# A change to a kernel

A Trainium2 kernel in raw Bass. Each change is traced through the code before it is run; then its result is given, and at the end why.

## The inputs

The reference program's inputs, by name, type and shape:

~~~text
L0_attn_x: float32 [2, 2048, 256]
L0_attn_w_attn: float32 [256, 768]
L0_attn_w_proj: float32 [256, 256]
L0_attn_lambda_q1: float32 [8]
L0_attn_lambda_q2: float32 [8]
L0_attn_lambda_k1: float32 [8]
L0_attn_lambda_k2: float32 [8]
L0_attn_gamma: float32 [16]
L0_ffn_gate_w: float32 [8, 256]
L0_ffn_beta: float32 [8]
L0_ffn_gate_proj_w: float32 [8, 256, 512]
L0_ffn_up_proj_w: float32 [8, 256, 512]
L0_ffn_down_proj_w: float32 [8, 512, 256]
L0_ffn_shared_gate_w: float32 [1, 256, 512]
L0_ffn_shared_up_w: float32 [1, 256, 512]
L0_ffn_shared_down_w: float32 [1, 512, 256]
L1_attn_in_proj_w: float32 [1024, 256]
L1_attn_conv_w: float32 [512, 1, 4]
L1_attn_conv_b: float32 [512]
L1_attn_x_proj_w: float32 [48, 512]
L1_attn_dt_proj_w: float32 [512, 16]
L1_attn_dt_proj_b: float32 [512]
L1_attn_A_log: float32 [512, 16]
L1_attn_D_skip: float32 [512]
L1_attn_out_proj_w: float32 [256, 512]
L1_ffn_k0: bool [512, 1024]
L1_ffn_k1: bool [1024, 1024]
L1_ffn_k2: bool [1024, 256]
L1_ffn_s0: float32 []
L1_ffn_s1: float32 []
L1_ffn_s2: float32 []
~~~

## The kernel

This version passes the check below. Parts that the changes do not touch are left out, as marked.

~~~python
import numpy as np
import concourse.bass as bass
from concourse import mybir
from contextlib import ExitStack
F32 = mybir.dt.float32
BF16 = mybir.dt.bfloat16
F16 = mybir.dt.float16
U32 = mybir.dt.uint32
U8 = mybir.dt.uint8
ACT = mybir.ActivationFunctionType
ALU = mybir.AluOpType
AX = mybir.AxisListType
P = 128
BATCH, T, D = 2, 2048, 256
N = BATCH * T
BLK = 512
NBLK = N // BLK
BPB = T // BLK
# ... lines 19 to 21 left out
HEADS, HD = 16, 8
VD = 2 * HD
# ... lines 24 to 26 left out
CREDIT = 1
LAMBDA_INIT = 0.2
NEG = -1e30
ST_T = T // P
NH = BATCH * HEADS
VW = 32
OC = VD + 1
DI = 512
CT = DI // P
NS = 16
# ... lines 37 to 43 left out
REG = N + P
RT = (2 * N + E * (P - 1)) // P + 1
# ... lines 46 to 48 left out
def credited(ctx, nc, sems, name):
    sems.append(ctx.enter_context(nc.semaphore(name)))
    return sems[-1]
class Chain:
    def __init__(self, eng, sem, per_turn=0):
        self.eng, self.sem, self.per, self.n, self.base = eng, sem, per_turn, 0, 0
    def turn(self, base):
        self.base, self.n = base, 0
    def mark(self, ins):
        ins.then_inc(self.sem, 1)
        self.n += 1
    def wait(self):
        self.eng.wait_ge(self.sem, self.base + self.n + CREDIT)
    def after(self, ins):
        self.mark(ins)
        self.wait()
    def end(self):
        assert self.n == self.per, (self.n, self.per)
def phase_norm_qkv(nc, io, keep, dram):
    with ExitStack() as ctx:
        sb = lambda name, shape, dt=F32: ctx.enter_context(nc.sbuf_tensor(name, shape, dt))
        ps = lambda name, shape, dt=F32: ctx.enter_context(nc.psum_tensor(name, shape, dt))
        sems = []
        sem = lambda name: credited(ctx, nc, sems, name)
# ... lines 73 to 88 left out
        before = sb("before", [P, P])
# ... lines 90 to 113 left out
        count = sb("count", [P, E])
# ... lines 115 to 144 left out
        scattered = ctx.enter_context(nc.semaphore("a_scattered"))
# ... lines 146 to 167 left out
        block = ctx.enter_context(nc.Block())
# ... lines 169 to 172 left out
        def _(sp):
            for s in sems:
# ... lines 175 to 178 left out
            sp.dma_start(beta[:], io["beta"].partition_broadcast(P)).then_inc(gate_in, 16)
# ... lines 180 to 183 left out
            def load(b):
                sp.wait_ge(xn_ready, b + CREDIT)
                sp.dma_start(x[:], x_blk[b]).then_inc(x_in, 16)
            def store(n, f):
# ... lines 188 to 190 left out
                rows = dram["q" if f < 2 else "k"]
# ... lines 192 to 208 left out
            for e in range(E):
                row = sp.value_load(tail[0:1, e:e + 1], min_val=e * REG, max_val=e * REG + N)
                sp.dma_start(dram["rows"][bass.ds(row, P), :], zeros[:]).then_inc(tail_out, 16)
# ... lines 212 to 218 left out
        def _(pool):
            c = Chain(pool, pchain)
            c.after(pool.memset(keep["ident"][:], 0.0))
            c.after(pool.affine_select(out=keep["ident"][:], in_=keep["ident"][:], compare_op=ALU.not_equal, fill=1.0,
                                       base=0, pattern=[[-1, P]], channel_multiplier=1))
            c.mark(pool.iota(iota_u[:, 0:E], pattern=[[1, E]], base=0, channel_multiplier=0))
            c.mark(pool.iota(iota_u[:, E:E + NT], pattern=[[P, NT]], base=0, channel_multiplier=0))
            c.mark(pool.iota(iota_u[:, E + NT:], pattern=[[1, RT]], base=0, channel_multiplier=0))
            c.wait()
            pool.tensor_copy(iota_f[:], iota_u[:]).then_inc(iota_ready, 1)
            c.mark(pool.memset(zeros[:], 0.0))
            c.mark(pool.memset(before[:], 1.0))
            c.after(pool.memset(ones[:], 1.0))
            pool.affine_select(out=before[:], in_=before[:], compare_op=ALU.is_gt, fill=0.0, base=0,
                               pattern=[[1, P]], channel_multiplier=-1).then_inc(consts, 1)
            for n in range(NBLK):
                pool.wait_ge(slot_ready, n + 1 + CREDIT)
                for k in range(2):
                    for j in range(TPB):
                        pool.indirect_dma_start(dram["rows"], bass.IndirectOffsetOnAxis(slot[n % 2][:, k, j:j + 1], 0),
                                                xn[n % 2][:, j, :], None).then_inc(scattered, 16)
                pool.wait_ge(scattered, 16 * 2 * TPB * (n + 1))
        @block.vector
        def _(dve):
            c = Chain(dve, dchain)
            def statistics(n):
# ... lines 245 to 247 left out
                c.wait()
# ... lines 249 to 251 left out
                c.wait()
                dve.tensor_scalar(rstd[:], mv[:, :, 1], EPS, None, ALU.add).then_inc(stats_ready, 1)
# ... lines 254 to 263 left out
            def choose(n):
# ... lines 265 to 270 left out
                c.wait()
# ... lines 272 to 274 left out
                c.wait()
# ... lines 276 to 280 left out
                c.wait()
# ... lines 282 to 300 left out
            def place_rows(n):
# ... lines 302 to 308 left out
                c.wait()
# ... lines 310 to 326 left out
            def tables():
# ... lines 328 to 332 left out
                c.wait()
# ... lines 334 to 346 left out
                c.wait()
# ... lines 348 to 355 left out
                c.wait()
# ... lines 357 to 388 left out
        def _(act):
# ... lines 390 to 457 left out
        def _(pe):
# ... lines 459 to 543 left out
def phase_experts(nc, io, keep, dram):
    with ExitStack() as ctx:
        sb = lambda name, shape, dt=F32: ctx.enter_context(nc.sbuf_tensor(name, shape, dt))
        ps = lambda name, shape, dt=F32: ctx.enter_context(nc.psum_tensor(name, shape, dt))
# ... lines 548 to 553 stand in the diff
        h = sb("h", [P, 2, M])
        hT = sb("hT", [P, 2, MT, P])
        y = sb("y", [P, 2, D])
# ... lines 557 to 563 left out
        xT_ready = sem("m_xT_ready")
        gu_done, sg_ready, h_ready = sem("m_gu_done"), sem("m_sg_ready"), sem("m_h_ready")
# ... lines 566 to 571 stand in the diff
            for i in range(first, lo):
                step(i, i % 2)
            with eng.Fori(0, (hi - lo) // 2) as j:
                for s in range(2):
                    step(2 * j + lo + s, s)
            for i in range(hi, last + 1):
                step(i, i % 2)
        def known(i, lo, hi=RT):
            return not isinstance(i, int) or lo <= i < hi
        def at(table, i):
            return table[:, i:i + 1] if isinstance(i, int) else table[:, bass.ds(i, 1)]
        def half(i, s):
# ... lines 584 to 590 stand in the diff
                if known(i, 2):
                    sp.wait_ge(x_turned, i - 1 + CREDIT)
                sp.dma_start(x[:, s], dram["rows"][bass.ds(row, P), :]).then_inc(x_in[s], 16)
            def store(i, s):
                sp.wait_ge(y_ready, i + 1 + CREDIT)
                rows = slice(N + i * P, N + (i + 1) * P) if isinstance(i, int) else bass.ds(i * P + N, P)
                sp.dma_start(dram["y"][rows, :], y[:, s]).then_inc(y_out[s], 16)
            def step(i, s):
                if known(i + 1, 0):
# ... lines 600 to 608 stand in the diff
                if known(i, 0):
                    act.wait_ge(gu_done, i + 1 + CREDIT)
                    if known(i, 2):
                        act.wait_ge(h_ready, i - 1 + CREDIT)
                    act.activation(sg[:, s], psG[:, s], ACT.Silu).then_inc(sg_ready, 1)
                if known(i - 1, 0):
                    act.wait_ge(h_turned, i + CREDIT)
                    if known(i - 1, 2):
                        act.wait_ge(d_done, i - 2 + CREDIT)
                    act.copy(hT[:, 1 - s].rearrange("p m t -> p (m t)"), psH[:, 1 - s].rearrange("p m t -> p (m t)"))\
                       .then_inc(hT_ready, 1)
            steps(act, step, 0, RT)
        @block.vector
        def _(dve):
            def step(i, s):
                if known(i + 1, 0):
                    dve.wait_ge(x_turned, i + 2 + CREDIT)
                    if known(i + 1, 2):
                        dve.wait_ge(gu_done, i + CREDIT)
                    dve.tensor_copy(xT[:, 1 - s], psX[:]).then_inc(xT_ready, 1)
                if known(i, 0):
                    dve.wait_ge(sg_ready, i + 1 + CREDIT)
                    if known(i, 2):
                        dve.wait_ge(h_turned, i - 1 + CREDIT)
                    dve.tensor_tensor(h[:, s], sg[:, s], psU[:, s], ALU.mult).then_inc(h_ready, 1)
                if known(i - 2, 0):
                    dve.wait_ge(d_done, i - 1 + CREDIT)
# ... lines 636 to 641 stand in the diff
            pe.wait_ge(keep["moe_w"], 16 * 3 * E)
            def turn_x(i, s):
                pe.wait_ge(x_in[s], 16 * half(i, s) + 16 + CREDIT)
                if known(i, 1):
                    pe.wait_ge(xT_ready, i + CREDIT)
                for k in range(KD):
                    ins = pe.transpose(psX[:, k], x[:, s, k * P:(k + 1) * P], keep["ident"][:])
                ins.then_inc(x_turned, 1)
            def step(i, s):
                if known(i, 0):
                    e = pe.value_load(at(keep["table"][0:1, 0], i), min_val=0, max_val=E - 1)
                    pe.wait_ge(xT_ready, i + 1 + CREDIT)
                    if known(i, 2):
                        pe.wait_ge(h_ready, i - 1 + CREDIT)
                    for w, dst in ((keep["wg"], psG), (keep["wu"], psU)):
                        for k in range(KD):
                            ins = pe.matmul(dst[:, s], xT[:, s, k], w[:, bass.ds(e, 1), k].rearrange("p o m -> p (o m)"),
                                            start=(k == 0), stop=(k == KD - 1))
                    ins.then_inc(gu_done, 1)
                if known(i + 1, 0):
                    turn_x(i + 1, 1 - s)
                if known(i - 2, 0):
                    e = pe.value_load(at(keep["table"][0:1, 0], i - 2), min_val=0, max_val=E - 1)
                    pe.wait_ge(hT_ready, i - 1 + CREDIT)
                    if known(i - 2, 1):
                        pe.wait_ge(y_ready, i - 2 + CREDIT)
                    for m in range(MT):
                        ins = pe.matmul(psY[:], hT[:, s, m], keep["wd"][:, bass.ds(e, 1), m].rearrange("p o d -> p (o d)"),
                                        start=(m == 0), stop=(m == MT - 1))
                    ins.then_inc(d_done, 1)
                if known(i - 1, 0):
                    pe.wait_ge(h_ready, i + CREDIT)
                    if known(i - 1, 2):
                        pe.wait_ge(hT_ready, i - 2 + CREDIT)
                    for m in range(MT):
                        ins = pe.transpose(psH[:, 1 - s, m], h[:, 1 - s, m * P:(m + 1) * P], keep["ident"][:])
                    ins.then_inc(h_turned, 1)
            steps(pe, step, -1, RT + 1)
# ... lines 680 to 693 left out
def later_loads(io, keep):
# ... lines 695 to 707 left out
    for i in range(2):
        for p in range(CT // 2):
            rows = slice(DI + p * 2 * P + i * P, DI + p * 2 * P + (i + 1) * P)
# ... lines 711 to 717 left out
    for n, name in enumerate(("conv_b", "dt_b", "D_skip")):
        for c in range(CT):
            got.append((keep["vec"][:, n, c:c + 1], io[name][c * P:(c + 1) * P].unsqueeze(1)))
    for n, name in enumerate(("s0", "s1", "s2")):
        got.append((keep["scal"][:, n:n + 1], io[name].partition_broadcast(P)))
    for g in range(P // VD):
        got.append((keep["gamma"][g * VD:(g + 1) * VD, :], io["gamma"].unsqueeze(1)))
    return got
def phase_attention(nc, io, keep, dram):
    with ExitStack() as ctx:
        sb = lambda name, shape, dt=F32: ctx.enter_context(nc.sbuf_tensor(name, shape, dt))
        ps = lambda name, shape, dt=F32: ctx.enter_context(nc.psum_tensor(name, shape, dt))
        sems = []
        sem = lambda name: credited(ctx, nc, sems, name)
        STEPS, ITEMS = score_steps(), max_items()
# ... lines 733 to 735 left out
        RING = 4
# ... lines 737 to 743 left out
        LAST = [max(k for k, s in enumerate(STEPS) if s[0] == c) for c in range(BPB)]
        DIAG = [k for k, (c, st, off, first) in enumerate(STEPS) if st >= TPB * c]
        MIX = 3
        GATHER, MIX_AT = TPB * 3 + 1, TPB * 6 + 1
        HALF = P // 2
# ... lines 749 to 756 stand in the diff
        nmax = sb("nmax", [P, 2 * ST_T])
# ... lines 758 to 766 stand in the diff
        rl = sb("rl", [P, ST_T])
        o1 = sb("o1", [P, ST_T, VD])
        o2 = sb("o2", [P, ST_T, VD])
        mix_x = [sb(f"mix_x{s}", [P, D]) for s in range(MIX)]
        mix_f = [sb(f"mix_f{s}", [P, D]) for s in range(MIX)]
# ... lines 772 to 793 stand in the diff
        prob_masked = sem("b_prob_masked")
        pv_done = sem("b_pv_done")
        ov_ready = sem("b_ov_ready")
        ring_full = sem("b_ring_full")
# ... lines 798 to 805 left out
        post_done = sem("b_post_done")
        mix_in = [sem(f"b_mix_in{s}") for s in range(MIX)]
        gathered = [ctx.enter_context(nc.semaphore(f"b_gathered{s}")) for s in range(2)]
        mix_step = sem("b_mix_step")
        mix_out = sem("b_mix_out")
        block = ctx.enter_context(nc.Block())
        q_rows = dram["q"].rearrange("b n x d t -> (b n) x d t")
        k_rows = dram["k"].rearrange("b n x d t -> (b n) x d t")
        v_rows = keep["v"][:].rearrange("p b h s d -> p (b h) s d")
        o_rows = keep["o"]
        def place_items():
            spans = [2 * (BLK - off) + 110 for c, st, off, first in STEPS]
            costs = [sum(w for i, ch, w in parts) + 100 for a, parts, masked in ITEMS]
            late, early, done = [[] for _ in STEPS], [[] for _ in STEPS], 0
            for x, cost in enumerate(costs):
# ... lines 821 to 825 left out
                (late if at >= 0 else early)[k].append(x)
            return late, early
# ... lines 828 to 832 left out
        def fills_at(g):
# ... lines 834 to 841 left out
            for m in (n - 1, n):
                for c in range(BPB):
                    if 0 <= m < NH and NSTEP * m + LAST[c] + FOLD == g:
                        got.append(("fold", m, c))
            return got
        FILLS = [fills_at(g) for g in range(END)]
        PLACE = {fill: at for at, fill in enumerate(START + [x for fills in FILLS for x in fills])}
        def freed(eng, fill):
            at = PLACE[fill]
# ... lines 851 to 856 left out
                    if 0 <= m < NH and NSTEP * m + LAST[c] + lag == g]
        @block.sync
# ... lines 859 to 867 stand in the diff
                    sp.wait_ge(scores_done, NSTEP * (n - RING + 1) + CREDIT)
                for a in range(2):
                    row, lo = 2 * n + a, HALF * a
                    sp.dma_start(qslab[u][lo:lo + 3 * HD, :], q_rows[row, 0].unsqueeze(0).to_broadcast([3, HD, T]))\
                      .then_inc(slab_in[u], 16)
                    sp.dma_start(qslab[u][lo + 3 * HD:lo + 5 * HD, :], q_rows[row, 1].unsqueeze(0).to_broadcast([2, HD, T]))\
                      .then_inc(slab_in[u], 16)
                    sp.dma_start(qslab[u][lo + 5 * HD:lo + 6 * HD, :], q_rows[row, 2]).then_inc(slab_in[u], 16)
                    for at, count in ((0, 3), (3, 2), (5, 1)):
                        sp.dma_start(kslab[u][lo + at * HD:lo + (at + count) * HD, :],
                                     k_rows[row, 0:count].rearrange("x d t -> (x d) t")).then_inc(slab_in[u], 16)
            def maxima(n):
                sp.wait_ge(mpart_ready, n + 1 + CREDIT)
                for a in range(2):
                    for x in range(3):
                        row = HALF * a + KM + x
                        sp.dma_start(qslab[n % RING][row:row + 1, :].rearrange("o (i t) -> o i t", t=P),
                                     mpart[a * ST_T:(a + 1) * ST_T, x, :]).then_inc(mrow_in, 16)
            tile_rows = lambda t, n: t[n * P:(n + 1) * P, :]
            def mix_load(n):
# ... lines 888 to 890 left out
                sp.dma_start(mix_f[n % MIX][:], tile_rows(dram["y"], n)).then_inc(mix_in[n % MIX], 16)
            def mix_store(n):
                sp.wait_ge(mix_step, 4 * (n + 1) + CREDIT)
                sp.dma_start(tile_rows(dram["xf"], n), mix_x[n % MIX][:]).then_inc(mix_out, 16)
                sp.wait_ge(mix_out, 16 * n + 16 + CREDIT)
            later = later_loads(io, keep)
# ... lines 897 to 904 stand in the diff
            for n in range(2, NH):
                load(n)
# ... lines 907 to 913 left out
            for n in range(NH - 3, NH):
                mix_store(n)
# ... lines 916 to 940 stand in the diff
                    pool.wait_ge(pv_done, NSTEP * (n - 1) + CREDIT)
                pool.tensor_copy(vaug[n % 2][:, :, 0:VD], v_rows[:, n]).then_inc(v_ready, 1)
# ... lines 943 to 954 left out
            def mask(n, k):
# ... lines 956 to 959 left out
                pool.affine_select(out=region, in_=region, compare_op=ALU.is_ge, fill=0.0, base=BLK * c + off - P * st,
                                   pattern=[[0, 2], [1, w]], channel_multiplier=-1).then_inc(prob_masked, 1)
            def combine(n):
                pool.wait_ge(rs_ready, n + 1 + CREDIT)
                pool.wait_ge(post_done, n + CREDIT)
                pool.tensor_tensor(o1[:], o[:, n % 2, :, 0, 0:VD], rs[:, :, 0:1].to_broadcast([P, ST_T, VD]), ALU.mult)\
                    .then_inc(pchain, 1)
                pool.tensor_tensor(o2[:], o[:, n % 2, :, 1, 0:VD], rl[:].unsqueeze(2).to_broadcast([P, ST_T, VD]),
                                   ALU.mult).then_inc(pchain, 1)
                pool.wait_ge(pchain, 2 * n + 2 + CREDIT)
                pool.tensor_tensor(o_rows[:, n], o1[:], o2[:], ALU.subtract).then_inc(post_done, 1)
            def gather(n):
                if n >= 2:
                    pool.wait_ge(mix_step, 4 * (n - 1) + CREDIT)
                for x in range(2):
                    at = x * TPB + n % TPB
                    pool.indirect_dma_start(routed[n % 2][:, x, :], None, dram["y"],
                                            bass.IndirectOffsetOnAxis(keep["yslot"][:, n // TPB, at:at + 1], 0))\
                        .then_inc(gathered[n % 2], 16)
            def mix(n, step):
                x, f, g = mix_x[n % MIX], mix_f[n % MIX], routed[n % 2]
                if step == 0:
                    pool.wait_ge(mix_in[n % MIX], 32 * (n // MIX + 1) + CREDIT)
                    pool.wait_ge(mix_step, 4 * n + CREDIT)
                    pool.tensor_tensor(mix_s[:], x[:], f[:], ALU.add).then_inc(mix_step, 1)
                elif step == 1:
                    pool.wait_ge(gathered[n % 2], 32 * (n // 2 + 1))
                    c = keep["c"][:, n // TPB].rearrange("p (x j) -> p x j", x=2)[:, :, n % TPB:n % TPB + 1]
                    pool.tensor_tensor(mix_w[:], g[:], c.to_broadcast([P, 2, D]), ALU.mult).then_inc(mix_step, 1)
                elif step == 2:
                    pool.wait_ge(mix_step, 4 * n + 2 + CREDIT)
                    pool.tensor_tensor(mix_s[:], mix_s[:], mix_w[:, 0], ALU.add).then_inc(mix_step, 1)
                else:
                    pool.wait_ge(mix_step, 4 * n + 3 + CREDIT)
                    pool.tensor_tensor(x[:], mix_s[:], mix_w[:, 1], ALU.add).then_inc(mix_step, 1)
# ... lines 995 to 997 left out
            for g in range(END):
# ... lines 999 to 1009 left out
                for m, c in sums_at(g, POST):
                    if c == BPB - 1:
# ... lines 1012 to 1019 stand in the diff
                if g >= BUFS:
                    act.wait_ge(pv_done, g - BUFS + 1 + CREDIT)
                act.activation(prob[g % BUFS][:, :, off:BLK], psS[g % 2][:, :, off:BLK], ACT.Exp).then_inc(prob_ready, 1)
            def copy_sum(n, c):
                act.wait_ge(pv_done, NSTEP * n + LAST[c] + 1 + CREDIT)
                act.copy(ov[c % 2][:], psV[:]).then_inc(ov_ready, 1)
            def copy_fold(n, c):
                at = PLACE[("fold", n, c)]
                act.wait_ge(ring_full, at + 1 + CREDIT)
                if n >= 2:
                    act.wait_ge(post_done, n - 1 + CREDIT)
                act.copy(o[:, n % 2, TPB * c:TPB * c + TPB].rearrange("p i a d -> p (i a d)"),
                         psR[at % BANKS][:, 0:TPB * 2 * OC]).then_inc(ring_free[at % BANKS], 1)
            def copy_max(n):
                at = PLACE[("turn", n, 0)]
                act.wait_ge(ring_full, at + 1 + CREDIT)
                act.wait_ge(mpart_ready, n + CREDIT)
                act.copy(mT[:], psR[at % BANKS][0:2 * ST_T, 0:P]).then_inc(ring_free[at % BANKS], 1)
            copy_max(0)
            for g in range(END):
                if g < TOTAL:
                    exponentials(g)
                for kind, n, c in FILLS[g]:
                    if kind == "fold":
                        copy_fold(n, c)
                    if kind == "turn":
                        copy_max(n)
                for n, c in sums_at(g, LAG):
                    copy_sum(n, c)
# ... lines 1049 to 1061 stand in the diff
                if u == 0:
# ... lines 1063 to 1069 stand in the diff
                count, lo = len(parts), BPB * i + ch
                at = PLACE[("max", n, x)]
                if x == 0 and n:
                    dve.wait_ge(nmax_ready, n + CREDIT)
                dve.wait_ge(ring_full, at + 1 + CREDIT)
                dve.tensor_reduce(pmax[:, a].rearrange("p i c -> p (i c)")[:, lo:lo + (count - 1) * NEXT + 1:NEXT],
                                  psR[at % BANKS][:, 0:count * w].rearrange("p (n w) -> p n w", w=w), AX.X, ALU.max)\
                   .then_inc(ring_free[at % BANKS], 1)
            def whole_max(n):
# ... lines 1079 to 1082 left out
                dve.tensor_reduce(nmax[:], pmax[:].rearrange("p a i c -> p (a i) c"), AX.X, ALU.max, negate=True)\
                   .then_inc(nmax_ready, 1)
            def weights(n):
                freed(dve, ("fold", n, BPB - 1))
# ... lines 1087 to 1089 left out
                dve.tensor_scalar(rl[:], rs[:, :, 1], lam[:, 1:2], None, ALU.mult).then_inc(rs_ready, 1)
# ... lines 1091 to 1097 left out
            for g in range(END):
                fills(FILLS[g])
                for n, c in sums_at(g, POST):
                    if c == BPB - 1:
# ... lines 1102 to 1108 stand in the diff
                    pe.wait_ge(ring_free[at % BANKS], at // BANKS + CREDIT)
                return psR[at % BANKS]
            def max_products(n, x):
                a, parts, masked = ITEMS[x]
                u, rows = n % RING, slice(HALF * a, HALF * a + KM)
                dst = take(("max", n, x))
                if x == 0:
                    pe.wait_ge(slab_in[u], 192 * (n // RING + 1) + CREDIT)
                for m, (i, ch, w) in enumerate(parts):
                    ins = pe.matmul(dst[:, m * w:(m + 1) * w], qslab[u][rows, i * P:(i + 1) * P],
                                    kslab[u][rows, ch * BLK:ch * BLK + w], start=(m == 0), stop=True,
# ... lines 1120 to 1122 left out
            def max_mask(n, x):
# ... lines 1124 to 1128 left out
                rows = slice(HALF * a, HALF * a + HALF)
                for part in range(2):
                    ins = pe.matmul(dst[:, :, w - P:w], ident_b[rows, part],
                                    mask_q[rows, part].unsqueeze(1).to_broadcast([HALF, len(parts), P]),
                                    start=False, stop=(part == 1), skip_group_check=True)
# ... lines 1134 to 1138 left out
            def fold_sum(n, c):
                pe.wait_ge(ov_ready, BPB * n + c + 1 + CREDIT)
                dst = take(("fold", n, c))
                for i in range(TPB):
                    ins = pe.matmul(dst[:, i * 2 * OC:(i + 1) * 2 * OC], ov[c % 2][:, i * P:(i + 1) * P],
# ... lines 1144 to 1154 left out
            def scores(g, order):
# ... lines 1156 to 1162 left out
                for a in order:
                    rows = slice(HALF * a, HALF * a + KS)
# ... lines 1165 to 1167 left out
            def value_products(g):
# ... lines 1169 to 1176 left out
                for a in range(2):
                    lo = (2 * a + st % 2) * VW
# ... lines 1179 to 1196 left out
def phase_project(nc, io, keep, dram):
    with ExitStack() as ctx:
        sb = lambda name, shape, dt=F32: ctx.enter_context(nc.sbuf_tensor(name, shape, dt))
        ps = lambda name, shape, dt=F32: ctx.enter_context(nc.psum_tensor(name, shape, dt))
        sems = []
        sem = lambda name: credited(ctx, nc, sems, name)
# ... lines 1203 to 1258 left out
        block = ctx.enter_context(nc.Block())
# ... lines 1260 to 1275 left out
        rows = lambda t, n: t[n * BLK:(n + 1) * BLK, :].rearrange("(j p) d -> p j d", p=P)
        @block.sync
        def _(sp):
            for s in sems + [keep["x_in"], keep["x1_in"]]:
                sp.sem_inc(s, CREDIT)
            def load(n):
                if n >= XF:
                    sp.wait_ge(x1_ready, n - XF + 1 + CREDIT)
                sp.dma_start(xf[n % XF][:], rows(dram["xf"], n)).then_inc(xf_in[n % XF], 16)
            for n in range(XF):
                load(n)
            for n in range(NBLK):
                sp.wait_ge(x1_ready, n + 1 + CREDIT)
                sp.dma_start(rows(dram["x1"], n), x1[n % 2][:]).then_inc(x1_out[n % 2], 16)
                if n + XF < NBLK:
                    load(n + XF)
                if n == 1:
                    sp.wait_ge(x1_out[0], 16 + CREDIT)
                    sp.dma_start(keep["x1"][:], rows(dram["x1"], 0)).then_inc(keep["x1_in"], 16)
                if n == 2:
                    sp.wait_ge(xnT_out[0], 16 + CREDIT)
                    sp.dma_start(keep["xT"][:], dram["xn2T"][:, :, 0:BLK].rearrange("k p t -> p k t"))\
                      .then_inc(keep["x_in"], 16)
            for s in range(2):
                sp.wait_ge(x1_out[s], 16 * (NBLK // 2) + CREDIT)
                sp.wait_ge(xnT_out[s], 16 * (NBLK // 2) + CREDIT)
        @block.gpsimd
        def _(pool):
            for n in range(NBLK):
                pool.wait_ge(ss_ready, n + CREDIT)
                ob = heads_of(n)
                pool.tensor_tensor(sq[:], ob, ob, ALU.mult).then_inc(sq_ready, 1)
        @block.scalar
        def _(act):
# ... lines 1310 to 1341 left out
            act.activation(a_exp[:], keep["a_log"][:], ACT.Exp).then_inc(a_exp_ready, 1)
            for x in range(4):
                copy_weight(x)
            for c in range(CT):
                for half in range(2):
                    rows = slice(P // 2 * half, P // 2 * (half + 1))
# ... lines 1348 to 1366 left out
        def _(dve):
            def head_squares(n):
                dve.wait_ge(sq_ready, n + 1 + CREDIT)
                dve.tensor_reduce(ss[:], sq[:], AX.X, ALU.add).then_inc(ss_ready, 1)
                dve.wait_ge(ss_ready, n + 1 + CREDIT)
                dve.tensor_scalar(var[:], ss[:], 1.0 / VD, EPS, ALU.mult, ALU.add).then_inc(var_ready, 1)
# ... lines 1373 to 1384 left out
            def residual(n):
# ... lines 1386 to 1390 left out
                dve.tensor_tensor(x1[n % 2][:], psO[n % 2][:], xf[n % XF][:], ALU.add).then_inc(x1_ready, 1)
# ... lines 1392 to 1402 left out
                dve.tensor_scalar(vare[:], mv[:, :, 1], EPS, None, ALU.add).then_inc(vare_ready, 1)
# ... lines 1404 to 1414 left out
            dve.tensor_scalar(wps[:], wp[:], gamma[:, 0:1], 1.0 - LAMBDA_INIT, ALU.mult, ALU.mult).then_inc(w_ready, 1)
# ... lines 1416 to 1422 left out
            dve.tensor_tensor(fac[:, 1:2], fac[:, 0:1], scal[:, 2:3], ALU.mult).then_inc(fac_ready, 1)
# ... lines 1424 to 1430 left out
            dve.tensor_scalar(keep["w0"][:], kd[:], sgn[:, 0:1], None, ALU.mult).then_inc(wchain, 1)
# ... lines 1432 to 1439 left out
        def _(pe):
            def turn_weight(x):
# ... lines 1442 to 1444 left out
                for m, raw in enumerate(parts):
                    rows = raw.shape[0]
# ... lines 1447 to 1486 left out
def phase_state_space(nc, io, keep, dram, out):
    with ExitStack() as ctx:
        sb = lambda name, shape, dt=F32: ctx.enter_context(nc.sbuf_tensor(name, shape, dt))
        ps = lambda name, shape, dt=F32: ctx.enter_context(nc.psum_tensor(name, shape, dt))
        sems = []
        sem = lambda name: credited(ctx, nc, sems, name)
# ... lines 1493 to 1495 left out
        SEG = NS * PAIR
# ... lines 1497 to 1502 left out
        HALF = P // 2
# ... lines 1504 to 1563 left out
        block = ctx.enter_context(nc.Block())
# ... lines 1565 to 1602 left out
        def places():
            got, count, until = {}, [0, 0], [0, 0]
# ... lines 1605 to 1620 left out
        def unit(g):
            blk, t = g // UNITS, g % UNITS
            pair, step = t // SEG, t % SEG
# ... lines 1624 to 1633 left out
        def _(sp):
            for s in sems:
# ... lines 1636 to 1664 left out
            for k in range(SPREADS):
                blk, step = k // (2 * NS), k % (2 * NS)
# ... lines 1667 to 1685 left out
        def _(pool):
# ... lines 1687 to 1689 left out
            for part in range(3):
                rows = slice(part * 2 * NS, (part + 1) * 2 * NS)
                ins = pool.affine_select(out=pick[rows], in_=pick[rows], compare_op=ALU.is_equal, fill=0.0, base=0,
                                         pattern=[[-1, 2 * NS]], channel_multiplier=1)
                c.after(ins) if part < 2 else c.mark(ins)
            def step_size(nb, c):
                pool.wait_ge(ln_ready, 2 * nb + c // PAIR + 1 + CREDIT)
                pool.tensor_tensor(dt_[:, c], dt_[:, c], cv[:, c % PAIR], ALU.add).then_inc(dt_ready, 1)
            def low_part(nb, kind, f):
# ... lines 1699 to 1702 left out
                hi, lo = (f1h, f1l) if kind == "l1" else (f2h, f2l)
                pool.tensor_tensor(lo[:, f], relu[:, x % 2], hi[:, f], ALU.subtract).then_inc(low_ready, 1)
# ... lines 1705 to 1707 left out
            def rest(nb, part):
                pool.wait_ge(xchain, 4 * nb + 2 * part + 1 + CREDIT)
# ... lines 1710 to 1713 left out
            def scaled_input(nb, c):
# ... lines 1715 to 1718 left out
                pool.tensor_tensor(dtx[:, c], dt_[:, c], xs[:, input_tile(nb, c)], ALU.mult).then_inc(dtx_ready, 1)
# ... lines 1720 to 1725 left out
            for g in range(ALL):
# ... lines 1727 to 1732 left out
                pool.tensor_tensor(hc[:, g % CR], h[:, g % HR], crep[:, g // PAIR % SPR], ALU.mult).then_inc(hc_ready, 1)
# ... lines 1734 to 1751 left out
        def _(act):
# ... lines 1753 to 1818 left out
            def log_exp(nb, pair):
                act.wait_ge(ab_ready, CT * nb + PAIR * (pair + 1) + CREDIT)
                act.activation(cv[:], cv[:], ACT.Exp, scale=-1.0).then_inc(ex_ready, 1)
# ... lines 1822 to 1835 left out
            def decay(g):
# ... lines 1837 to 1840 left out
                act.activation(a[:, g % AR], dt_[:, c], ACT.Exp, scale=a_neg[:, c, s:s + 1]).then_inc(a_ready, 1)
# ... lines 1842 to 1900 left out
        def _(dve):
# ... lines 1902 to 1909 left out
            def input_term(g):
# ... lines 1911 to 1916 left out
                dve.tensor_tensor(psU[g % 2][:], dtx[:, c], psX[g // PAIR % 2][:], ALU.mult).then_inc(u_ready, 1)
            def scan(g):
# ... lines 1919 to 1925 left out
                dve.tensor_tensor_scan(h[:, g % HR], a[:, g % AR], psU[g % 2][:],
                                       0.0 if blk % BPB == 0 else state[:, c, s:s + 1],
                                       ALU.mult, ALU.add).then_inc(h_ready, 1)
            def gate(nb, pair):
                dve.wait_ge(y_added, NS * (2 * nb + pair + 1) + CREDIT)
                dve.wait_ge(sz_ready, nb + 1 + CREDIT)
                for j in range(PAIR):
                    c = PAIR * pair + j
                    dve.tensor_tensor(sz[:, nb % 2, c], psY[j][:], sz[:, nb % 2, c], ALU.mult).then_inc(ys_ready, 1)
            def sign_out(nb, f):
# ... lines 1936 to 1939 left out
                dve.scalar_tensor_tensor(out=r[:, 2 * f:2 * f + 2].rearrange("p j d -> p (j d)"),
                                         in0=psW[s][:], scalar=fac[:, 1:2],
                                         in1=x1[:, 2 * f:2 * f + 2].rearrange("p j d -> p (j d)"),
                                         op0=ALU.mult, op1=ALU.add).then_inc(free[s], 1)
            def add_out(nb, j):
# ... lines 1945 to 1947 left out
                dve.tensor_tensor(r[:, 2 * j:2 * j + 2].rearrange("p j d -> p (j d)"), psW[s][:],
                                  r[:, 2 * j:2 * j + 2].rearrange("p j d -> p (j d)"), ALU.add).then_inc(free[s], 1)
# ... lines 1950 to 1978 left out
        def _(pe):
# ... lines 1980 to 2055 left out
            def add_states(k):
                blk, t, c, s = unit(PAIR * k)
                if s == 0:
                    pe.wait_ge(ys_ready, PAIR * (k // NS) + CREDIT)
                    for m in range(PAIR):
                        for half in range(2):
                            rows = slice(HALF * half, HALF * half + HALF)
# ... lines 2063 to 2065 left out
                for m in range(PAIR):
                    for half in range(2):
                        rows = slice(HALF * half, HALF * half + HALF)
# ... lines 2069 to 2075 left out
            for g in range(ALL):
# ... lines 2077 to 2080 left out
                for kind, e, lo, hi in PLAN[blk][t]:
                    if kind in ("xz", "cv", "xd", "dt"):
                        input_products(block_of(blk, kind, e), kind, e, lo, hi)
                    elif kind == "out":
                        out_products(blk - 1, e, lo, hi)
                    else:
                        sign_products(blk, kind, e, lo, hi)
# ... lines 2088 to 2093 left out
def build(nc, io, out):
    with ExitStack() as ctx:
        scratch = lambda name, shape, dt=F32: nc.dram_tensor(name, shape, dt, kind="Internal").ap()
        dram = {
            "rows": scratch("rows_d", [E * REG, D]),
            "y": scratch("y_d", [TT * P, D]),
            "q": scratch("q_d", [BATCH, 2 * HEADS, 3, HD, T], BF16),
            "k": scratch("k_d", [BATCH, 2 * HEADS, 3, HD, T], BF16),
# ... lines 2102 to 2106 left out
        sb = lambda c, name, shape, dt=F32: c.enter_context(nc.sbuf_tensor(name, shape, dt))
        far = lambda name, shape, dt=F32: ctx.enter_context(nc.sbuf_tensor(name, shape, dt, side="right"))
        keep = {
# ... lines 2110 to 2116 left out
            "later_in": ctx.enter_context(nc.semaphore("later_in")),
            "x_in": ctx.enter_context(nc.semaphore("d_x_in")),
# ... lines 2119 to 2124 stand in the diff
            keep["v"] = sb(attn, "v_all", [P, BATCH, HEADS, ST_T, VD])
            with ExitStack() as moe:
                keep["hot"] = sb(moe, "hot_all", [P, NBLK, 2, TPB, E])
                keep["slot"] = sb(moe, "slot_all", [P, NBLK, 2 * TPB])
                keep["table"] = sb(moe, "table", [P, 2, RT], I32)
                keep["wg"] = sb(moe, "wg", [P, NE, KD, M])
# ... lines 2131 to 2136 stand in the diff
            keep["raw_out"] = sb(attn, "raw_out", [P, KD, DI])
            keep["raw_x"] = sb(attn, "raw_x", [XD, DI])
            keep["raw_dt"] = sb(attn, "raw_dt", [P, CT, RANK])
            keep["k0"] = sb(attn, "k0", [P, 2 * KD, F1], U8)
            keep["k1"] = sb(attn, "k1", [P, FT, F1], U8)
            keep["k2"] = sb(attn, "k2", [P, FT, D], U8)
# ... lines 2143 to 2148 stand in the diff
            keep["wdtT"] = far("wdtT", [RANK, DI])
            keep["w0"] = far("w0", [P, KD, F1], F16)
# ... lines 2151 to 2156 left out
            phase_project(nc, io, keep, dram)
        phase_state_space(nc, io, keep, dram, out)
_SHORT = {
    "L0_attn_x": "x", "L0_attn_w_attn": "w_attn", "L0_attn_w_proj": "w_proj", "L0_attn_lambda_q1": "lq1",
    "L0_attn_lambda_q2": "lq2", "L0_attn_lambda_k1": "lk1", "L0_attn_lambda_k2": "lk2", "L0_attn_gamma": "gamma",
# ... lines 2162 to 2168 left out
def kernel(**inputs):
# ... lines 2170 to 2174 left out
    arrays, io = {}, {}
    for name, short in _SHORT.items():
# ... lines 2177 to 2180 left out
        io[short] = nc.dram_tensor(f"in_{name}_dram", a.shape, _mybir.dt.from_np(a.dtype), kind="ExternalInput").ap()
    io["x"] = io["x"].rearrange("b t d -> (b t) d")
    out = nc.dram_tensor("out_0_dram", (BATCH, T, D), _mybir.dt.float32, kind="ExternalOutput").ap()
# ... lines 2184 to 2186 left out
~~~

## The check

Each version is built for the chip and then run in the instruction-level simulator with its race detector on. The run must end, and the outputs must be finite and agree with the reference within bounds. A version can fail by a data race, a semaphore race, a deadlock, NaN or inf, wrong values, a read of memory that it has not written, or a refusal by the build. The simulator fills memory that was never written with NaN and refuses most reads of bytes that still belong to an earlier tile. The race detector takes semaphore waits and drains, with what follows from them, as order. Queue order serves between TensorE's matmuls and transposes, except in the row-tile case below; on another engine it does not order a compute instruction's write after an earlier compute instruction's read, whatever the distance. It also counts as data races, when nothing orders them, two engines on one PSUM bank and 32-partition quadrant, reads included; two matmuls from different row tiles of one tiling mode into one bank and quadrant; and two Pool instructions in which different Q7 cores both read or both write the same 16 partitions, the cores being counted from each operand's start partition. A wait on an engine's compute instruction covers its earlier compute instructions. Most reads of SBUF or PSUM bytes last written under another tensor's name are refused, padding included.

## Change 1, to the kernel above

~~~diff
--- before.py
+++ after.py
@@ -548,6 +548,11 @@
         sems = []
         sem = lambda name: credited(ctx, nc, sems, name)
         MT = M // P
+        HALF = P // 2
+        SLABS = 2
+        kslabs, qslabs = keep["kslabs"], keep["qslabs"]
+        ident_b, mask_q, fold, lam_in, lam_s = (keep[x] for x in ("ident_b", "mask_q", "fold", "lam_in", "lam_s"))
+        lam_w = sb("lam_w", [P, 2, HD])
         x = sb("x_e", [P, 2, D])
         xT = sb("xT_e", [P, 2, KD, P])
         sg = sb("sg", [P, 2, M])
@@ -566,6 +571,10 @@
         h_turned, hT_ready = sem("m_h_turned"), sem("m_hT_ready")
         d_done, y_ready = sem("m_d_done"), sem("m_y_ready")
         y_out = [sem(f"m_y_out{s}") for s in range(2)]
+        early_made = sem("m_early_made")
+        lam_load = sem("m_lam_load")
+        lam_step = sem("m_lam_step")
+        slab_in = keep["early_in"]
         block = ctx.enter_context(nc.Block())
         def steps(eng, step, first, last):
             lo, hi = 4, RT - 2
@@ -584,7 +593,7 @@
             return (i - s) // 2
         @block.sync
         def _(sp):
-            for s in sems:
+            for s in sems + slab_in:
                 sp.sem_inc(s, CREDIT)
             def load(i, s):
                 row = sp.value_load(at(keep["table"][0:1, 1], i), min_val=0, max_val=E * REG - P)
@@ -600,9 +609,48 @@
                     load(i + 1, 1 - s)
                 if known(i - 4, 0):
                     store(i - 4, s)
-            steps(sp, step, -1, RT + 3)
+            load(0, 0)
+            for w, name in enumerate(("lq1", "lk1", "lq2", "lk2")):
+                sp.dma_start(lam_in[:, w, :], io[name].partition_broadcast(P)).then_inc(lam_load, 16)
+            q_rows = dram["q"].rearrange("b n x d t -> (b n) x d t")
+            k_rows = dram["k"].rearrange("b n x d t -> (b n) x d t")
+            sp.wait_ge(early_made, 2 * SLABS + CREDIT)
+            for n in range(SLABS):
+                for a in range(2):
+                    row, lo = 2 * n + a, HALF * a
+                    for at_, count, part in ((0, 3, 0), (3, 2, 1), (5, 1, 2)):
+                        sp.dma_start(qslabs[n][lo + at_ * HD:lo + (at_ + count) * HD, :],
+                                     q_rows[row, part].unsqueeze(0).to_broadcast([count, HD, T])).then_inc(slab_in[n], 16)
+                    for at_, count in ((0, 3), (3, 2), (5, 1)):
+                        sp.dma_start(kslabs[n][lo + at_ * HD:lo + (at_ + count) * HD, :],
+                                     k_rows[row, 0:count].rearrange("x d t -> (x d) t")).then_inc(slab_in[n], 16)
+            steps(sp, step, 0, RT + 3)
             for s in range(2):
                 sp.wait_ge(y_out[s], 16 * (RT // 2) + CREDIT)
+            for n in range(SLABS):
+                sp.wait_ge(slab_in[n], 192 + CREDIT)
+        @block.gpsimd
+        def _(pool):
+            c = Chain(pool, early_made)
+            c.wait()
+            for n in range(SLABS):
+                for a in range(2):
+                    c.mark(pool.memset(kslabs[n][HALF * a + 32:HALF * a + HALF, :], 1.0))
+            c.wait()
+            c.after(pool.memset(ident_b[:], 0.0))
+            c.after(pool.memset(mask_q[:], 0.0))
+            c.after(pool.memset(fold[:], 0.0))
+            for a in range(2):
+                rows = slice(HALF * a, HALF * a + HALF)
+                for part in range(2):
+                    c.mark(pool.affine_select(out=ident_b[rows, part], in_=ident_b[rows, part], compare_op=ALU.not_equal,
+                                              fill=1.0, base=HALF * part, pattern=[[-1, P]], channel_multiplier=1))
+                    c.mark(pool.affine_select(out=mask_q[rows, part], in_=mask_q[rows, part], compare_op=ALU.is_ge,
+                                              fill=NEG, base=HALF * part, pattern=[[-1, P]], channel_multiplier=1))
+            c.wait()
+            for odd in range(2):
+                c.after(pool.affine_select(out=fold[:], in_=fold[:], compare_op=ALU.not_equal, fill=1.0,
+                                           base=-VW * odd, pattern=[[-2 * VW, 2], [-1, OC]], channel_multiplier=1))
         @block.scalar
         def _(act):
             def step(i, s):
@@ -636,6 +684,11 @@
                     if known(i - 2, 2):
                         dve.wait_ge(y_out[s], 16 * half(i - 2, s) + CREDIT)
                     dve.tensor_copy(y[:, s], psY[:]).then_inc(y_ready, 1)
+            lc = Chain(dve, lam_step)
+            dve.wait_ge(lam_load, 64 + CREDIT)
+            lv = lam_in[:].rearrange("p (m w) d -> p m w d", w=2)
+            lc.after(dve.tensor_tensor(lam_w[:], lv[:, :, 0], lv[:, :, 1], ALU.mult))
+            lc.after(dve.tensor_reduce(lam_s[:], lam_w[:], AX.X, ALU.add))
             steps(dve, step, -1, RT + 1)
         @block.tensor
         def _(pe):
@@ -749,8 +802,10 @@
         KM = 6 * HD
         KS = KM + 3
         NEXT = TPB * BPB + 1
-        kslab = [sb(f"kslab{u}", [P, T], BF16) for u in range(RING)]
-        qslab = [sb(f"qslab{u}", [P, T], BF16) for u in range(RING)]
+        SLABS = 2
+        ident_b, mask_q, fold, lam_s = (keep[x] for x in ("ident_b", "mask_q", "fold", "lam_s"))
+        kslab = keep["kslabs"] + [sb(f"kslab{u}", [P, T], BF16) for u in range(SLABS, RING)]
+        qslab = keep["qslabs"] + [sb(f"qslab{u}", [P, T], BF16) for u in range(SLABS, RING)]
         vaug = [sb(f"vaug{u}", [P, ST_T, VW]) for u in range(2)]
         prob = [sb(f"prob{s}", [P, 2, BLK]) for s in range(BUFS)]
         pmax = sb("pmax", [P, 2, ST_T, BPB])
@@ -758,9 +813,6 @@
         mT = sb("mT", [2 * ST_T, P])
         mrest = sb("mrest", [2 * ST_T, 2, P])
         mpart = sb("mpart", [2 * ST_T, 3, P], BF16)
-        ident_b = sb("ident_b", [P, 2, P], BF16)
-        mask_q = sb("mask_q", [P, 2, P], BF16)
-        fold = sb("fold", [P, 2, OC])
         ov = [sb(f"ov{s}", [P, BLK]) for s in range(2)]
         o = sb("o_head", [P, 2, ST_T, 2, OC])
         rs = sb("rs", [P, ST_T, 2])
@@ -772,22 +824,15 @@
         routed = [sb(f"routed{s}", [P, 2, D]) for s in range(2)]
         mix_w = sb("mix_w", [P, 2, D])
         mix_s = sb("mix_s", [P, D])
-        lam_in = sb("lam_in", [P, 4, HD])
-        lam_w = sb("lam_w", [P, 2, HD])
-        lam_s = sb("lam_s", [P, 2])
         lam_e = sb("lam_e", [P, 2])
         lam = sb("lam", [P, 2])
         psS = [ps(f"psS{s}", [P, 2, BLK]) for s in range(2)]
         psR = [ps(f"psR{s}", [P, BLK]) for s in range(BANKS)]
         psV = ps("psVo", [P, BLK])
-        lam_load = sem("b_lam_load")
         lam_step = sem("b_lam_step")
-        lam_exp = sem("b_lam_exp")
-        lam_ready = sem("b_lam_ready")
         masks = sem("b_masks")
-        ones_ready = sem("b_ones_ready")
         setup = sem("b_setup")
-        slab_in = [sem(f"b_slab_in{u}") for u in range(RING)]
+        slab_in = keep["early_in"] + [sem(f"b_slab_in{u}") for u in range(SLABS, RING)]
         mrow_in = sem("b_mrow_in")
         scores_done = sem("b_scores_done")
         prob_ready = sem("b_prob_ready")
@@ -859,9 +904,7 @@
         def _(sp):
             for s in sems:
                 sp.sem_inc(s, CREDIT)
-            for w, name in enumerate(("lq1", "lk1", "lq2", "lk2")):
-                sp.dma_start(lam_in[:, w, :], io[name].partition_broadcast(P)).then_inc(lam_load, 16)
-            sp.wait_ge(ones_ready, 2 * RING + CREDIT)
+            sp.wait_ge(masks, 2 * (RING - SLABS) + CREDIT)
             def load(n):
                 u = n % RING
                 if n >= RING:
@@ -897,8 +940,6 @@
             def load_weights(n):
                 for dst, src in later[2 * n:2 * n + 2]:
                     sp.dma_start(dst, src).then_inc(keep["later_in"], 16)
-            load(0)
-            load(1)
             maxima(0)
             mix_load(0)
             mix_load(1)
@@ -916,25 +957,11 @@
         @block.gpsimd
         def _(pool):
             c = Chain(pool, masks)
-            for u in range(RING):
+            c.wait()
+            for u in range(SLABS, RING):
                 for a in range(2):
-                    pool.memset(kslab[u][HALF * a + 32:HALF * a + HALF, :], 1.0).then_inc(ones_ready, 1)
-            pool.wait_ge(ones_ready, 2 * RING + CREDIT)
-            c.mark(pool.memset(ident_b[:], 0.0))
-            c.mark(pool.memset(mask_q[:], 0.0))
-            c.mark(pool.memset(fold[:], 0.0))
+                    c.mark(pool.memset(kslab[u][HALF * a + 32:HALF * a + HALF, :], 1.0))
             c.wait()
-            for a in range(2):
-                rows = slice(HALF * a, HALF * a + HALF)
-                for part in range(2):
-                    c.mark(pool.affine_select(out=ident_b[rows, part], in_=ident_b[rows, part], compare_op=ALU.not_equal,
-                                              fill=1.0, base=HALF * part, pattern=[[-1, P]], channel_multiplier=1))
-                    c.mark(pool.affine_select(out=mask_q[rows, part], in_=mask_q[rows, part], compare_op=ALU.is_ge,
-                                              fill=NEG, base=HALF * part, pattern=[[-1, P]], channel_multiplier=1))
-            c.wait()
-            for odd in range(2):
-                c.after(pool.affine_select(out=fold[:], in_=fold[:], compare_op=ALU.not_equal, fill=1.0,
-                                           base=-VW * odd, pattern=[[-2 * VW, 2], [-1, OC]], channel_multiplier=1))
             pool.wait_ge(setup, 1 + CREDIT)
             def values(n):
                 if n >= 2:
@@ -1012,8 +1039,8 @@
                         combine(m)
         @block.scalar
         def _(act):
-            act.wait_ge(lam_step, 2 + CREDIT)
-            act.activation(lam_e[:], lam_s[:], ACT.Exp).then_inc(lam_exp, 1)
+            act.wait_ge(lam_step, CREDIT)
+            act.activation(lam_e[:], lam_s[:], ACT.Exp).then_inc(lam_step, 1)
             def exponentials(g):
                 off = STEPS[g % NSTEP][2]
                 act.wait_ge(scores_done, g + 1 + CREDIT)
@@ -1049,13 +1076,10 @@
         @block.vector
         def _(dve):
             lc = Chain(dve, lam_step)
-            dve.wait_ge(lam_load, 64 + CREDIT)
-            lv = lam_in[:].rearrange("p (m w) d -> p m w d", w=2)
-            lc.after(dve.tensor_tensor(lam_w[:], lv[:, :, 0], lv[:, :, 1], ALU.mult))
-            lc.after(dve.tensor_reduce(lam_s[:], lam_w[:], AX.X, ALU.add))
-            dve.wait_ge(lam_exp, 1 + CREDIT)
+            dve.wait_ge(lam_step, 1 + CREDIT)
+            lc.n += 1
             lc.after(dve.tensor_tensor(lam[:, 0:1], lam_e[:, 0:1], lam_e[:, 1:2], ALU.subtract))
-            dve.tensor_scalar(lam[:, 1:2], lam[:, 0:1], LAMBDA_INIT, None, ALU.add).then_inc(lam_ready, 1)
+            lc.after(dve.tensor_scalar(lam[:, 1:2], lam[:, 0:1], LAMBDA_INIT, None, ALU.add))
             for u in range(2):
                 lc.mark(dve.memset(vaug[u][:, :, VD + 1:VW], 0.0))
                 ins = dve.memset(vaug[u][:, :, VD:VD + 1], 1.0)
@@ -1063,7 +1087,6 @@
                     lc.mark(ins)
             ins.then_inc(setup, 1)
             lc.after(dve.memset(pmax[:], NEG))
-            dve.wait_ge(lam_ready, 1 + CREDIT)
             def take_max(n, x):
                 a, parts, masked = ITEMS[x]
                 i, ch, w = parts[0]
@@ -1102,7 +1125,6 @@
                         weights(n)
         @block.tensor
         def _(pe):
-            pe.wait_ge(masks, 13 + CREDIT)
             def take(fill):
                 at = PLACE[fill]
                 if at >= BANKS:
@@ -2119,6 +2141,7 @@
             "x1_in": ctx.enter_context(nc.semaphore("d_x1_in")),
             "moe_w": ctx.enter_context(nc.semaphore("moe_w")),
         }
+        early = ExitStack()
         with ExitStack() as attn:
             keep["c"] = sb(attn, "c_all", [P, NBLK, 2 * TPB])
             keep["yslot"] = sb(attn, "yslot_all", [P, NBLK, 2 * TPB], I32)
@@ -2131,6 +2154,15 @@
                 keep["wu"] = sb(moe, "wu", [P, NE, KD, M])
                 keep["wd"] = sb(moe, "wd", [P, NE, M // P, D])
                 phase_norm_qkv(nc, io, keep, dram)
+                side = lambda name, shape, dt: early.enter_context(nc.sbuf_tensor(name, shape, dt, side="right"))
+                keep["kslabs"] = [side(f"kslab{u}", [P, T], BF16) for u in range(2)]
+                keep["qslabs"] = [side(f"qslab{u}", [P, T], BF16) for u in range(2)]
+                keep["ident_b"] = side("ident_b", [P, 2, P], BF16)
+                keep["mask_q"] = side("mask_q", [P, 2, P], BF16)
+                keep["fold"] = side("fold", [P, 2, OC], F32)
+                keep["lam_in"] = side("lam_in", [P, 4, HD], F32)
+                keep["lam_s"] = side("lam_s", [P, 2], F32)
+                keep["early_in"] = [early.enter_context(nc.semaphore(f"b_slab_in{u}")) for u in range(2)]
                 phase_experts(nc, io, keep, dram)
             keep["o"] = sb(attn, "o_all", [P, NH, ST_T, VD])
             keep["raw_in"] = sb(attn, "raw_in", [P, ET, D])
@@ -2143,6 +2175,7 @@
             keep["wp"] = sb(attn, "wp", [P, KD, D])
             keep["gamma"] = sb(attn, "gamma", [P, 1])
             phase_attention(nc, io, keep, dram)
+            early.close()
             keep["winT"] = far("winT", [P, KD, 2 * DI])
             keep["woutT"] = far("woutT", [P, CT, D])
             keep["wxT"] = far("wxT", [P, CT, XD])
~~~

### Trace

1. The diff, hunk by hunk.
 - Experts, names: HALF, SLABS=2, kept tensors, new lam_w [P,2,HD].
 - Experts, semaphores: early_made, lam_load, lam_step (credited through `sems`), and slab_in = keep["early_in"].
 - Credit loop becomes `sems + slab_in`.
 - Experts sync: load(0,0) hoisted; four lam DMAs, a wait, 24 slab DMAs; steps starts at 0; two end waits.
 - Experts gpsimd: a new stream of memsets and affine_selects. Experts vector: lam product and sum.
 - Attention buffers: slabs 0 and 1, ident_b, mask_q, fold and lam_s come from keep; lam_exp, lam_ready and ones_ready go; slab_in[0:2] is kept.
 - Attention sync: waits masks at 2*(RING-SLABS)+CREDIT; load(0) and load(1) removed.
 - Attention gpsimd: only slabs 2 and 3 are memset. Scalar and vector: lam chain recounted.
 - Attention tensor: `pe.wait_ge(masks, 13 + CREDIT)` removed.
 - build: `early` stack on the right side, closed after attention.

2. Allocation. The right-side tensors are two kslabs and two qslabs of 2048*2 = 4096 B each, plus small ones. Attention already held them, so only the experts total grows, by about 17 KiB; NE, M and E are left out, so no total can be formed. Lifetime: `early` opens before the experts' own semaphores and closes after attention's, before `far` takes winT. The nesting is last-in first-out on the right side and for the semaphores.

3. Sync in experts. Old step(-1, 1) did only `load(0, 0)`; known(-5, 0) is false. The hoisted call is therefore the same, and step(0, 0) next loads 1 into slot 1. Does the wait on early_made block for ever? `sp.wait_ge(early_made, 2 * SLABS + CREDIT)` needs 5; Pool waits only for the credit 1, then four memsets give 5. No cycle.

4. Slab counts. Per slab: 2 values of a, 3 q transfers and 3 k transfers, 12*16 = 192. With the credit that is 193, as in `sp.wait_ge(slab_in[n], 192 + CREDIT)`. In attention, slab 0 is next loaded at n=4, reaching 385 = 192*2+1, which matches `192 * (n // RING + 1) + CREDIT`. Attention's `sems` omits these two, so there is no second credit. For count 1, to_broadcast([1, HD, T]) has as many elements as the [8, T] destination.

5. Bytes of the slabs. Memsets write partitions 32..63 and 96..127 under the kslab names; transfers write 0..47 and 64..111 after early_made 5, so the overlap 32..47 is ordered. Rows 48..50 of ones remain for KS = 51. The q maxima rows still come from `maxima(n)`. Written before read, under the same names.

6. Pool in experts. Counts: 4 memsets, wait 5; ident_b 5, mask_q 6, fold 7, each waited; eight affine_selects to 15, wait 16; fold 16 and 17, each waited. The affine_selects for a=0 and a=1 touch partitions 0..63 and 64..127 of each tensor, and the two parts touch different columns. The memset starting at partition 32 and the full memset from 0 put different cores on the same partitions, but `c.wait()` stands between them. No Pool race appears.

7. Lam in experts. `dve.wait_ge(lam_load, 64 + CREDIT)` covers 4*16 plus the credit, and both results are waited through lam_step at 2 and 3. Its DMAs are issued before the wait on early_made, so the vector stream is not stuck.

8. Lam in attention. ACT waits for lam_step 1 (the credit), then raises it to 2. DVE waits 2, sets n=1; the subtract makes 3 and is waited; tensor_scalar makes 4 and is waited. Each wait needs every increment so far. That also covers the removed lam_ready wait. The explicit wait for CREDIT on ACT and the opening `c.wait()` on Pool each put the first increment after SP's credit.

9. The same question for PE: what puts its first increment of ring_full after SP's credit of ring_full? SP credits attention's semaphores inside the block: `for s in sems: sp.sem_inc(s, CREDIT)`. In the kernel before, PE's first fill waited at `pe.wait_ge(slab_in[u], 192 * (n // RING + 1) + CREDIT)`; slab_in[0] got its 192 from DMAs that SP issued after that whole loop. So PE was behind all credits, besides its wait on masks.

 After the change slab_in[0] stands at 193 when attention begins, by the experts' end wait. The masks wait is gone. `take` waits only for `at >= BANKS`. Thus PE can run the first fills, at 0 and up, with no wait that follows any attention credit.

10. Values on ring_full. The consumers wait for `at + 1 + CREDIT`: fill 0 needs 2. Intended: credit 1 plus fill 0. Possible now: fill 0 plus fill 1, with the credit not yet given, provided BANKS is at least 2. PSUM: psS is two tensors of [P,2,512] fp32, four banks; psV is one; three of eight are left for psR if BANKS fills them (its value is left out). Items of n=0 fill those banks before any ring_free wait.

 Does the DVE consumer itself stand behind the credit of ring_full? It waits for lam_step, but lam_step is created before ring_full, so SP's loop credits it earlier; that value does not show ring_full credited. DVE's `setup` increment adds no such wait, and pmax is waited on lam_step too. So the wait at 2 can be met by {credit, fill 0} or {fill 0, fill 1}. Data would still follow fill 0, as PE's matmuls complete in order by the Trainium skill's TensorE page; yet the check counts a wait that different increments can meet as a fault in itself.

11. Could a left-out line restore the order? The line that increments ring_full in max_products is left out, and so are max_mask's opening and the order of PE's main loop. PLACE puts START first, and copy_max(0) expects a fill ("turn", 0, 0), which follows the maxima of n=0. Scores wait for maxima rows, so they cannot precede. Nothing printed shows a credit wait on PE ahead of the first fill.

12. Remaining places. SP in attention waits for masks 5 after credit and four memsets; load(2) then writes slab 2, and PE reads it behind slab_in[2]. maxima(0) needs only fills of slab 0, already loaded, so there is no deadlock. ident_b, mask_q, fold and lam_s are all waited by their makers in experts, before that block ends. The q and k stores precede in phase one; its closing waits are left out.

13. Weighing. Counts, bytes and lifetimes close. One fault stands: removing the masks wait while slab_in[0] is already full lets PE increment ring_full unordered with SP's credit, so the first ring_full wait has two ways to be met. The forecast is a semaphore race early in attention, with some doubt over left-out PE lines and how strictly credits are tracked.

Verdict before the run: it fails with a semaphore race (chance of passing: 36 in 100).

### Result

The version failed with a semaphore race.

~~~text
SemaphoreRace: DVE (I-11492) waits for semaphore $169 b_ring_full >= 2, which can be met by PE (I-16324) (incremented it to 1), PE (I-16325) (incremented it to 2) and also by PE (I-16324) (incremented it to 1), SP (I-3901) (incremented it to 4): on hardware the wait may pass after either.
~~~

## Trying a fix

Steps 9 and 10 found this fault. DVE (I-11492) needs b_ring_full >= 2; PE (I-16324) and PE (I-16325) can supply it without SP's credit (I-3901, shown reaching 4). PE must follow the credits. ACT's wait on lam_step alone leaves ACT, DVE and Pool similarly early.

~~~diff
--- before.py
+++ after.py
@@ -1040,5 +1040,5 @@
         @block.scalar
         def _(act):
-            act.wait_ge(lam_step, CREDIT)
+            act.wait_ge(mix_out, CREDIT)
             act.activation(lam_e[:], lam_s[:], ACT.Exp).then_inc(lam_step, 1)
             def exponentials(g):
@@ -1126,4 +1126,5 @@
         @block.tensor
         def _(pe):
+            pe.wait_ge(mix_out, CREDIT)
             def take(fill):
                 at = PLACE[fill]
~~~

The printed list creates mix_out last, so its credit follows every other credit of attention. PE then fills behind them; ACT does too, and through lam_step and setup so do DVE and Pool. The mix_out transfers are issued after that credit, so their increments are safely ordered, and no cycle arises because SP credits before its first wait. A second fault in left-out loops remains possible, but seems less likely than a pass. Chance of passing: 85 in 100.

The patched version passed the check.

The pass confirms that both waits together remove the reported race; the patched version was not run on a chip. The PE wait puts the fills behind the credit of `ring_full`. The ACT wait puts DVE's wait behind that credit too, through `lam_step`. No run tested either wait alone, so the pair may be more order than needed, and "PE must follow the credits" was not shown to be the only cure. Both starts now wait for the end of SP's credit loop; the early loads and setup stay. The forecast's words on left-out loops were a guess that the pass bears out.

## Why change 1 failed

The rule comes from the message: a wait must not be reachable by different sets of increments. The credit loop runs in list order, and before the change PE's first fill waited for `slab_in[u]` at 193, fed by loads that SP issued after that loop. So every credit preceded PE's first `ring_full` increment. The change fills `slab_in[0]` in the experts phase, so in attention that wait passes at once. DVE also stood behind every credit before, by its wait for `lam_load` at 65, whose transfers SP issued after the loop; that wait moved to the experts phase as well, so neither the fills nor the DVE wait now follows the credit.

On a chip the reported wait looks harmless, despite the message's closing words. Both sets contain PE (I-16324), the first fill, likely the data this wait needs; the Trainium skill's TensorE page says matmuls complete in program order. A late credit only delays this wait.

The trace in hindsight. Step 9 decided it: "PE can run the first fills" with no wait that follows a credit; step 10 then named the two sets the message prints. Step 13 is false in "removing the masks wait while slab_in[0] is already full lets PE": the old wait `13 + CREDIT` followed SP's credits only up to `ones_ready`, which precede that of `ring_full` in the list, so for PE the full slab semaphore alone lost the order. Steps 10 and 11 leaned on left-out lines (`BANKS`, the order of PE's main loop); the message settles that no earlier wait held PE behind the credit of `ring_full`, since three fills came before it. The patched version supplies that order with a wait on `mix_out`, the semaphore credited last.

To carry over. When loads move into an earlier phase, check whether their semaphore's wait also kept an engine behind the start-of-phase credits; if it is now already satisfied, that engine's first increments can race with the credits, unless the engine that waits for them is itself behind those credits.
